# Router gating weights: sigmoid taken directly from the affinity PSUM bank in place of silu divided by affinity

A Trainium2 kernel in raw Bass, reviewed for correctness before it was run.

## The reference

~~~python
import numpy as np
import jax
import jax.numpy as jnp
def _softmax(x, axis=-1):
    return jax.nn.softmax(x, axis=axis)
def _gelu(x):
    return jax.nn.gelu(x, approximate=True)
def _silu(x):
    return jax.nn.silu(x)
def _sigmoid(x):
    return jax.nn.sigmoid(x)
def _layernorm(x, axis=-1, eps=1e-05):
    m = jnp.mean(x, axis=axis, keepdims=True)
    v = jnp.var(x, axis=axis, keepdims=True)
    return (x - m) / jnp.sqrt(v + eps)
def _scatter_add(tgt, idx, src, axis=0):
    return tgt.at[idx].add(src)
def _segment_sum(src, seg, n):
    return jax.ops.segment_sum(src, seg, n)
kernel_name = 'mk_macaron_d1_jaxref_r8_663ae5'
def setup_inputs(seed: int=0):
    np.random.seed(seed)
    _w = jnp.asarray
    def _L0_attn_setup():
        import jax, jax.numpy as jnp
        import numpy as np
        import math
        DIM_EMB = 128
        DIM_QK = 128
        DIM_V = 128
        NORM_FACT = 1.0 / math.sqrt(DIM_EMB)
        key = jax.random.key(seed)
        k0, k1, k2, k3 = jax.random.split(key, 4)
        x = jax.random.normal(k0, (4, 512, DIM_EMB), dtype=jnp.float32)
        s = 1.0 / math.sqrt(DIM_EMB)
        Wq = jax.random.uniform(k1, (DIM_QK, DIM_EMB), jnp.float32, -s, s)
        Wk = jax.random.uniform(k2, (DIM_QK, DIM_EMB), jnp.float32, -s, s)
        Wv = jax.random.uniform(k3, (DIM_V, DIM_EMB), jnp.float32, -s, s)
        return {'x': x, 'Wq': Wq, 'Wk': Wk, 'Wv': Wv}
    _L0_attn_in = _L0_attn_setup()
    def _L0_ffn_setup():
        import jax, jax.numpy as jnp
        import numpy as np
        TOP_K = 8
        key = jax.random.key(seed)
        ks = jax.random.split(key, 6)
        B, S, D, F, E = (2, 128, 128, 64, 64)
        x = jax.random.normal(ks[0], (B, S, D), dtype=jnp.float32)
        centroids = jax.random.normal(ks[1], (E, D), dtype=jnp.float32) * 0.05
        expert_biases = jnp.zeros((E,), dtype=jnp.float32)
        Ws_up = jax.random.normal(ks[2], (D, F), dtype=jnp.float32) / np.sqrt(D)
        Ws_down = jax.random.normal(ks[3], (F, D), dtype=jnp.float32) / np.sqrt(F)
        W_up = jax.random.normal(ks[4], (E, D, F), dtype=jnp.float32) / np.sqrt(D)
        W_down = jax.random.normal(ks[5], (E, F, D), dtype=jnp.float32) / np.sqrt(F)
        return {'x': x, 'centroids': centroids, 'expert_biases': expert_biases, 'Ws_up': Ws_up, 'Ws_down': Ws_down, 'W_up': W_up, 'W_down': W_down}
    _L0_ffn_in = _L0_ffn_setup()
    _d = {'L0_attn_x': _L0_attn_in['x'], 'L0_attn_Wq': _L0_attn_in['Wq'], 'L0_attn_Wk': _L0_attn_in['Wk'], 'L0_attn_Wv': _L0_attn_in['Wv'], 'L0_ffn_centroids': _L0_ffn_in['centroids'], 'L0_ffn_expert_biases': _L0_ffn_in['expert_biases'], 'L0_ffn_Ws_up': _L0_ffn_in['Ws_up'], 'L0_ffn_Ws_down': _L0_ffn_in['Ws_down'], 'L0_ffn_W_up': _L0_ffn_in['W_up'], 'L0_ffn_W_down': _L0_ffn_in['W_down']}
    _x0 = _d['L0_attn_x']
    _d['L0_attn_x'] = jax.random.normal(jax.random.fold_in(jax.random.key(seed), 1), (1, 2048, 128), dtype=_x0.dtype)
    del _x0
    return _d
def reference(L0_attn_x, L0_attn_Wq, L0_attn_Wk, L0_attn_Wv, L0_ffn_centroids, L0_ffn_expert_biases, L0_ffn_Ws_up, L0_ffn_Ws_down, L0_ffn_W_up, L0_ffn_W_down):
    def _L0_attn_ref(x, Wq, Wk, Wv):
        import jax, jax.numpy as jnp
        import numpy as np
        import math
        DIM_EMB = 128
        DIM_QK = 128
        DIM_V = 128
        NORM_FACT = 1.0 / math.sqrt(DIM_EMB)
        q = jnp.einsum('bne,de->bnd', x, Wq)
        k = jnp.einsum('bne,de->bnd', x, Wk)
        v = jnp.einsum('bne,de->bnd', x, Wv)
        logits = jnp.einsum('bnd,bmd->bnm', q, k)
        score = jax.nn.softmax(logits, axis=-1) * NORM_FACT
        att = jnp.einsum('bnm,bmv->bnv', score, v)
        return att
    def _L0_ffn_ref(x, centroids, expert_biases, Ws_up, Ws_down, W_up, W_down):
        import jax, jax.numpy as jnp
        import numpy as np
        TOP_K = 8
        B, S, D = x.shape
        E = centroids.shape[0]
        T = B * S
        xf = x.reshape(T, D)
        shared = jax.nn.silu(xf @ Ws_up) @ Ws_down
        aff = xf @ centroids.T
        biased = aff + expert_biases
        _, idx = jax.lax.top_k(biased, TOP_K)
        sel = jnp.take_along_axis(aff, idx, axis=1)
        w = jax.nn.sigmoid(sel)
        w = w / (jnp.sum(w, axis=-1, keepdims=True) + 1e-08)
        cw = jnp.zeros((T, E), dtype=x.dtype).at[jnp.arange(T)[:, None], idx].add(w)
        h = jax.nn.silu(jnp.einsum('td,edf->etf', xf, W_up))
        y = jnp.einsum('etf,efd->etd', h, W_down)
        routed = jnp.einsum('etd,te->td', y, cw)
        return (shared + routed).reshape(B, S, D)
    x = L0_attn_x
    x = x + 0.5 * _L0_ffn_ref(_layernorm(x, axis=-1), L0_ffn_centroids, L0_ffn_expert_biases, L0_ffn_Ws_up, L0_ffn_Ws_down, L0_ffn_W_up, L0_ffn_W_down)
    x = x + _L0_attn_ref(_layernorm(x, axis=-1), L0_attn_Wq, L0_attn_Wk, L0_attn_Wv)
    x = x + 0.5 * _L0_ffn_ref(_layernorm(x, axis=-1), L0_ffn_centroids, L0_ffn_expert_biases, L0_ffn_Ws_up, L0_ffn_Ws_down, L0_ffn_W_up, L0_ffn_W_down)
    return x
_drawn_inputs = setup_inputs
def setup_inputs(seed=0):
    import zlib
    import numpy as np
    out = dict(_drawn_inputs(seed))
    spreads = {'L0_ffn_expert_biases': (0.0, 0.1)}
    factors = {}
    for name, (base, spread) in spreads.items():
        noise = np.random.default_rng([zlib.crc32(name.encode()), seed]).standard_normal(out[name].shape)
        drawn = base * np.exp(spread * noise) if base else spread * noise
        out[name] = jnp.asarray(drawn.astype(out[name].dtype))
    for name, factor in factors.items():
        out[name] = (out[name] * factor).astype(out[name].dtype)
    return out
~~~

## The kernel before

This version passed the check below.

Parts that the change does not touch are left out, as marked.

~~~python
import itertools
from contextlib import ExitStack
import concourse.bass as bass
from concourse import mybir
F32 = mybir.dt.float32
F32R = mybir.dt.float32r
ALU = mybir.AluOpType
ACT = mybir.ActivationFunctionType
AX = mybir.AxisListType.X
P = 128
CH = 512
TPC = CH // P
EPS = 1e-5
TOP = 8
LAG = 4
NG, NGP = 3, 5
NH = 4
NB = 6
EARLY = 4
STORE = 30
GT = 2
PRE = 8
LEAD = 2
T_XT, T_AFF = 12, 13
SHARE = (0, 0, 1, 7)
LOWEST = -3.4e38
TINY = 1e-15
def macaron_kernel(nc, x_d, wup_d, wdn_d, wsup_d, wsdn_d, cent_d, bias_d, wq_d, wk_d, wv_d, gates_d, out_d):
    T, D = x_d.shape
    E = cent_d.shape[1]
    F = wsup_d.shape[1]
    assert D == P and 2 * F == P and 2 * E == P and T % CH == 0
    NT = T // P
    NCH = T // CH
    PAIRS = E // 2
    UNITS = PAIRS + 1
    NQ = NT // GT
    GW = GT * P
    KB = T // CH
    NORM = 1.0 / float(D) ** 0.5
    NR = 4
    WP = 8
    PW = E * F // WP
    x_v = x_d.rearrange("(t p) d -> p t d", p=P)
    out_v = out_d.rearrange("(t p) d -> p t d", p=P)
    with ExitStack() as ctx:
        def sb(name, shape, dt=F32, stack=ctx):
            return stack.enter_context(nc.sbuf_tensor(name, shape, dt))
        def sem(name):
            return ctx.enter_context(nc.semaphore(name))
        x = sb("x", [P, NT, D])
        ident = sb("ident", [P, P])
        spread = sb("spread", [P, E], F32R)
        wup = [sb("wup_hi", [P, E * F], F32R), sb("wup_lo", [P, E * F], F32R)]
        wdn = [sb("wdn_hi", [P, PAIRS, D], F32R), sb("wdn_lo", [P, PAIRS, D], F32R)]
        early = ctx.enter_context(ExitStack())
        xnT_b = [sb("xnT_hi_b", [P, 2, CH], F32R, early)]
        xn_b, _ = sb("xn_b", [P, TPC, D], F32, early), sb("gap_b", [P, CH], F32, early)
        xnT_b.append(sb("xnT_lo_b", [P, 2, CH], F32R, early))
        biased_b, aff_b = sb("biased_b", [P, TPC, E], F32, early), sb("aff_b", [P, TPC, E], F32, early)
        early.close()
        qT = [sb("qT_hi", [P, T], F32R), sb("qT_lo", [P, T], F32R)]
        kT = [sb("kT_hi", [P, T], F32R), sb("kT_lo", [P, T], F32R)]
        v = [sb("v_hi", [P, NT, D], F32R), sb("v_lo", [P, NT, D], F32R)]
        SM = E + F + 2 * D
        small = [sb("small_hi", [P, SM], F32R), sb("small_lo", [P, SM], F32R)]
        wsdn = [sb("wsdn_hi", [F, D], F32R), sb("wsdn_lo", [F, D], F32R)]
        bias = sb("bias", [P, E])
        mhalf = sb("mhalf", [P, TPC])
        eps = sb("eps", [P, 6])
        cen = [s[:, 0:E] for s in small]
        wsup = [s[:, E:E + F] for s in small]
        wv, wqk = ([s[:, E + F + i * D:E + F + (i + 1) * D] for s in small] for i in range(2))
        LOADED = E + F + D
        cwT = sb("cwT", [P, CH], F32R)
        stat = sb("stat", [P, 2, TPC, 6])
        mv = sb("mv", [P, 2, TPC, 2])
        rs = sb("rs", [P, 2, 4, TPC])
        rec = sb("rec", [P, TPC, E])
        sil = sb("sil", [P, TPC, E])
        rest = sb("rest", [P, TPC, E])
        top = sb("top", [P, TPC, TOP])
        wsum = sb("wsum", [P, 2, TPC])
        cw2 = sb("cw2", [P, TPC, 2 * E])
        ffn = ctx.enter_context(ExitStack())
        sel = sb("sel", [P, EARLY, 2, F], F32R, ffn)
        gates = sb("gates", [E, CH], F32, ffn)
        wide = sb("wide", [P, NB, CH], F32, ffn)
        xnT_a = [sb("xnT_hi_a", [P, 2, CH], F32R, ffn), sb("xnT_lo_a", [P, 2, CH], F32R, ffn)]
        xn_a = sb("xn_a", [P, TPC, D], F32, ffn)
        biased_a, aff_a = sb("biased_a", [P, TPC, E], F32, ffn), sb("aff_a", [P, TPC, E], F32, ffn)
        gated = sb("gated", [P, NG, CH], F32, ffn)
        with ExitStack() as first:
            raw = sb("raw", [P, NR, PW], F32, first)
        gap = sb("gap", [P, 2, CH], F32, ffn)
        yT = sb("yT", [P, CH], F32, ffn)
        xn2 = sb("xn2", [P, TPC, D], F32, ffn)
        with ExitStack() as first:
            raws = sb("raws", [P, E + F + 3 * D], F32, first)
            rawd = sb("rawd", [F, D], F32, first)
        gpart = [sb("gpart_hi", [P, NGP, CH], F32R, ffn), sb("gpart_lo", [P, NGP, CH], F32R, ffn)]
        ffn.close()
        xnT, xn = [xnT_a, xnT_b], [xn_a, xn_b]
        biased, aff = [biased_a, biased_b], [aff_a, aff_b]
        pT = [sb("pT_hi", [P, 2, NT, GW], F32R), sb("pT_lo", [P, 2, NT, GW], F32R)]
        prow = sb("prow", [P, T])
        pmax = sb("pmax", [P, KB])
        nmax = sb("nmax", [P, 2])
        psums = sb("psums", [P, NT, KB])
        pinv = sb("pinv", [P, 2, GT, 2])
        oT = [sb("oT_hi", [P, GW], F32R), sb("oT_lo", [P, GW], F32R)]
        bank = [ctx.enter_context(nc.psum_tensor(f"bank{i}", [P, CH], F32)) for i in range(4)]
        lrow = ctx.enter_context(nc.psum_tensor("lrow", [P, 4 * CH], F32))
        hid = [lrow[:, i * CH:(i + 1) * CH] for i in range(NH)]
        gate = [bank[3][:, :], bank[1][:, :]]
        yacc = [bank[0], bank[1]]
        mp, mq = bank[2], bank[3]
        tb, ob = [bank[2], bank[3]], [bank[0], bank[1]]
        s_eps = sem("eps_made")
        s_x = [sem(f"x_in{c}") for c in range(NCH)]
        s_small, s_bias = sem("small_in"), sem("bias_in")
        s_raw = [sem(f"raw_in{i}") for i in range(NR)]
        s_out = sem("out_stored")
        s_pool = sem("pool_step")
        s_id, s_spread = sem("ident_made"), sem("spread_made")
        s_wh, s_wl = sem("small_hi_made"), sem("small_lo_made")
        s_whi = sem("weight_piece_hi")
        s_w = sem("weight_piece_split")
        s_sel = sem("sel_piece_made")
        s_gates, s_gout = sem("gates_copied"), sem("gates_stored")
        s_wide = [sem(f"gates_spread{i}") for i in range(NB)]
        s_hid, s_gate = sem("hidden_ready"), sem("gate_ready")
        s_silu, s_gated = sem("silu_done"), sem("gated_done")
        s_ghi, s_glo, s_glop = sem("gated_hi_done"), sem("gated_lo_done_dve"), sem("gated_lo_done_pool")
        s_down = sem("down_done")
        s_dve = sem("dve_step")
        p_st, p_rs, p_xn, p_xT, p_hi, p_lo = (sem("p_" + n) for n in ("stats", "rstd", "xn", "xT", "hi", "lo"))
        p_aff, p_affs, p_bias, p_max, p_sil, p_top, p_w, p_inv, p_cw, p_cwT, p_cwr = (
            sem("p_" + n) for n in ("aff", "aff_read", "biased", "max", "sil", "top", "w", "inv", "cw", "cwT", "cwT_read"))
        e_y, e_yT, e_x, e_st, e_rs, e_xn, e_xT, e_hi, e_lo = (
            sem("e_" + n) for n in ("y", "yT", "x", "stats", "rstd", "xn", "xT", "hi", "lo"))
        e_pr, e_prhi, e_prlo = sem("e_proj"), sem("e_proj_hi"), sem("e_proj_lo")
        e_vhi, e_v = sem("e_value_hi"), sem("e_value_lo")
        w_T, w_hi, w_lo, w_A, w_Ahi, w_Alo = (sem("w_" + n) for n in ("turned", "turned_hi", "turned_lo", "qk", "qk_hi", "qk_lo"))
        a_l, a_mx, a_exp, a_t, a_thi, a_tlo = (sem("a_" + n) for n in ("logits", "max", "exp", "pT", "pT_hi", "pT_lo"))
        a_o, a_oc, a_ol, a_oT, a_x = (sem("a_" + n) for n in ("o", "o_hi", "o_lo", "oT", "x"))
        wqT = [qT[h][:, 0:D] for h in range(2)]
        wkT = [qT[h][:, D:2 * D] for h in range(2)]
        def chunk(parts, c):
            return [a[:, c * CH:(c + 1) * CH] for a in parts]
        def proj_bank(c):
            return bank[0][:, :] if c == NCH - 1 else mq[:, :]
        def values(c, h):
            return v[h][:, c * TPC:(c + 1) * TPC, :]
# ... lines 155 to 170 left out
        def wait_low(eng, U):
            pool = on_pool(U % UNITS)
            eng.wait_ge(s_glop if pool else s_glo, lows(U, pool))
        def flat(t):
            return t[:, :, :].rearrange("p t d -> p (t d)")
        def gated_at(U):
# ... lines 177 to 194 left out
        def _(sp):
# ... lines 196 to 201 left out
            sp.dma_start(rawd[:, :], wsdn_d).then_inc(s_small, 16)
            sp.dma_start(bias[:, :], bias_d.partition_broadcast(P)).then_inc(s_bias, 16)
            def load_piece(k):
                if k >= NR:
# ... lines 206 to 238 left out
            sp.wait_ge(s_out, 16 * NCH)
        @block.gpsimd
        def _(pool):
            steps = [0]
            def link(ins):
                steps[0] += 1
                ins.then_inc(s_pool, 1)
                pool.wait_ge(s_pool, steps[0])
            def rstd(k, n, stats, done):
                pool.wait_ge(stats, n + 1)
                ve, y = (rs[:, k, i, :] for i in range(2))
                link(nc.gpsimd.tensor_scalar(ve, mv[:, k, :, 1], EPS, None, ALU.add))
                nc.gpsimd.tensor_tensor(y, ve, mhalf[:, :], ALU.pow).then_inc(done, 1)
            def piece_lo(k):
                pool.wait_ge(s_whi, k + 1)
                nc.gpsimd.tensor_tensor(piece(k, 1), raw[:, k % NR, :], piece(k, 0).bitcast(F32), ALU.subtract).then_inc(s_w, 1)
            def weights(n):
                pool.wait_ge(p_sil, n + 1)
                pool.wait_ge(p_top, n + 1)
                link(nc.gpsimd.tensor_tensor(rec[:, :, :], rec[:, :, :], sil[:, :, :], ALU.mult))
                nc.gpsimd.tensor_tensor(rec[:, :, :], rec[:, :, :], rest[:, :, :], ALU.mult).then_inc(p_w, 1)
            def normed_weights(n):
                pool.wait_ge(p_inv, n + 1)
                inv = wsum[:, 1, :].unsqueeze(2).to_broadcast([P, TPC, E])
                nc.gpsimd.tensor_tensor(cw2[:, :, 0:E], rec[:, :, :], inv, ALU.mult).then_inc(p_cw, 1)
            def value_parts(c):
                pool.wait_ge(e_xn, TPC * (c + 1))
                nc.gpsimd.tensor_copy(values(c, 0), xn2[:, :, :]).then_inc(e_vhi, 1)
                pool.wait_ge(e_vhi, c + 1)
                nc.gpsimd.tensor_tensor(values(c, 1), xn2[:, :, :], values(c, 0).bitcast(F32), ALU.subtract).then_inc(e_v, 1)
            nc.gpsimd.memset(eps[:, 0:1], EPS).then_inc(s_eps, 1)
            link(nc.gpsimd.memset(ident[:, :], 0.0))
            nc.gpsimd.affine_select(out=ident[:, :], in_=ident[:, :], compare_op=ALU.not_equal, fill=1.0,
                                    base=0, pattern=[[-1, P]], channel_multiplier=1).then_inc(s_id, 1)
            link(nc.gpsimd.memset(mhalf[:, :], -0.5))
            for f in range(2):
                for c in range(NCH):
# ... lines 276 to 281 left out
                    for u in range(UNITS):
                        if on_pool(u):
                            low_part(nc.gpsimd, n * UNITS + u).then_inc(s_glop, 1)
                        if n == 0 and u % 2 == 0 and PRE + u // 2 < 2 * WP:
                            piece_lo(PRE + u // 2)
# ... lines 287 to 300 left out
        def _(act):
            def silu_unit(u, n):
                U = n * UNITS + u
                m = P if u else F
                act.wait_ge(s_hid, U + 1)
                dst = hid[U % NH]
                if early_unit(u, n):
                    if nth_gated(u, n) > NB:
                        act.wait_ge(s_gated, nth_gated(u, n) - NB)
                    dst = wide[:, slot_of(u, n), :]
                nc.scalar.activation(dst[0:m, :], hid[U % NH][0:m, :], ACT.Silu).then_inc(s_silu, 1)
            def hi_unit(u, n):
                U = n * UNITS + u
                m = P if u else F
                if u:
                    act.wait_ge(s_gated, nth_gated(u, n))
                else:
                    act.wait_ge(s_silu, U + 1)
                if U >= NGP:
                    act.wait_ge(s_down, U - NGP + 1)
                nc.scalar.copy(gpart[0][0:m, U % NGP, :], gated_at(U)[0:m, :]).then_inc(s_ghi, 1)
            def pro_hi(n):
                act.wait_ge(p_xT, n + 1)
                nc.scalar.copy(xnT[n // NCH][0][:, n % 2, :], mp[:, :]).then_inc(p_hi, 1)
            def pro_sil(n):
                act.wait_ge(p_affs, n + 1)
                nc.scalar.activation(sil[:, :, :], aff[n // NCH][:, :, :], ACT.Silu).then_inc(p_sil, 1)
            def pro_cwT(n):
                act.wait_ge(p_cwT, n + 1)
                if n % NCH == 0:
                    nc.scalar.copy(cwT[:, :], mp[:, :]).then_inc(p_cwr, 1)
                if n:
                    act.wait_ge(s_gout, 16 * n)
                nc.scalar.copy(gates[:, :], mp[0:E, :]).then_inc(s_gates, 1)
            def epi_y(n):
                act.wait_ge(s_down, (n + 1) * UNITS)
                if n:
                    act.wait_ge(e_yT, n)
                nc.scalar.mul(yT[:, :], yacc[n % 2][:, :], 0.5).then_inc(e_y, 1)
            def last_rms():
                act.wait_ge(s_eps, 1)
                nc.scalar.activation(eps[:, 4:5], eps[:, 0:1], ACT.Sqrt)
                act.wait_ge(e_st, NCH)
                nc.scalar.activation(rs[:, 1, 0, :], mv[:, 1, :, 1], ACT.Sqrt, bias=eps[:, 0:1]).then_inc(e_rs, 1)
                nc.scalar.activation(eps[:, 5:6], eps[:, 0:1], ACT.Exp)
            def epi_hi(c):
                act.wait_ge(e_xT, c + 1)
                nc.scalar.copy(chunk(kT, c)[0], mq[:, :]).then_inc(e_hi, 1)
            def epi_proj_hi(c):
                act.wait_ge(e_pr, c + 1)
                nc.scalar.copy(chunk(qT, c)[0], proj_bank(c)).then_inc(e_prhi, 1)
            def turned_hi():
                act.wait_ge(w_T, 1)
                nc.scalar.copy(qT[0][:, 0:2 * D], bank[1][:, 0:2 * D]).then_inc(w_hi, 1)
            def qk_hi():
                act.wait_ge(w_A, 1)
                nc.scalar.copy(wqk[0], bank[1][:, 2 * D:3 * D]).then_inc(w_Ahi, 1)
            def piece_hi(k):
                act.wait_ge(s_raw[k % NR], 16 * (k // NR + 1))
                nc.scalar.copy(piece(k, 0), raw[:, k % NR, :]).then_inc(s_whi, 1)
            def make_sel():
                cols = spread[:, 0:2 * EARLY].bitcast(F32).rearrange("p (i e) -> p i e", e=2)
                nc.scalar.copy(sel[:, :, :, :], cols.unsqueeze(3).to_broadcast([P, EARLY, 2, F])).then_inc(s_sel, 1)
            act.wait_ge(s_small, 16 * 6)
            nc.scalar.copy(small[0][:, 0:LOADED], raws[:, 0:LOADED]).then_inc(s_wh, 1)
            nc.scalar.copy(wsdn[0][:, :], rawd[:, :]).then_inc(s_wh, 1)
            act.wait_ge(s_spread, 1)
            make_sel()
            for f in range(2):
                for c in range(NCH):
# ... lines 371 to 382 left out
                            turned_hi()
                            pro_cwT(n)
                    for u in range(UNITS):
                        if c or u >= LEAD:
                            silu_unit(u, n)
                        if n == 0 and u % 2 == 0 and PRE + u // 2 < 2 * WP:
                            piece_hi(PRE + u // 2)
                        if u or c:
                            hi_unit(*((u - 1, n) if u else (UNITS - 1, n - 1)))
                        if c + 1 < NCH:
                            if u == 9:
                                pro_hi(n + 1)
                            if u == 15:
                                pro_sil(n + 1)
                            if u == 25:
                                pro_cwT(n + 1)
                        if c:
                            if u == 5:
                                epi_y(n - 1)
                            if f == 0 and u == 21:
                                epi_hi(c - 1)
                            if f == 0 and u == 25:
                                epi_proj_hi(c - 1)
                        if n == 0 and u == 10:
                            qk_hi()
# ... lines 408 to 413 left out
                if f == 0:
                    def exp_bank(t, j):
                        if j == 0:
                            act.wait_ge(a_mx, t + 1)
                        if t:
                            act.wait_ge(a_t, KB * (t - 1) + j + 1)
                        nc.scalar.activation(prow[:, j * CH:(j + 1) * CH], lrow[:, j * CH:(j + 1) * CH], ACT.Exp,
                                             bias=nmax[:, t % 2:t % 2 + 1], accum_out=psums[:, t, j:j + 1]).then_inc(a_exp, 1)
                    def turn_hi(t, q):
                        act.wait_ge(a_t, 4 * t + q + 1)
                        if t // GT >= 2 and t % GT == 0 and q == 0:
                            act.wait_ge(a_o, t // GT - 1)
                        nc.scalar.copy(pT[0][:, t // GT % 2, 4 * q:4 * q + 4, t % GT * P:(t % GT + 1) * P],
                                       tb[q % 2][:, :].rearrange("p (k n) -> p k n", n=P)).then_inc(a_thi, 1)
                    def o_copy(g):
                        act.wait_ge(a_o, g + 1)
                        if g:
                            act.wait_ge(a_oT, g)
                        nc.scalar.copy(oT[0][:, :], ob[g % 2][:, 0:GW]).then_inc(a_oc, 1)
                    for t in range(NT):
# ... lines 434 to 455 left out
        def _(dve):
            steps = [0]
            def link(ins):
                steps[0] += 1
                ins.then_inc(s_dve, 1)
                dve.wait_ge(s_dve, steps[0])
            def gate_unit(u, n):
                U = n * UNITS + u
# ... lines 464 to 472 left out
                else:
                    dve.wait_ge(s_wide[slot_of(u, n)], 32 * landed(u, n))
                    a, b = hid[U % NH], g
                nc.vector.tensor_tensor(gated_at(U), a, b, ALU.mult).then_inc(s_gated, 1)
            def lo_unit(u, n):
                if not on_pool(u):
# ... lines 479 to 488 left out
            def normed(k, n, c, dst, ready, done, tiles=range(TPC)):
                if 0 in tiles:
                    dve.wait_ge(ready, n + 1)
                    ve, y, t, r = (rs[:, k, i, :] for i in range(4))
                    link(nc.vector.tensor_tensor(t, y, ve, ALU.mult))
                    link(nc.vector.scalar_tensor_tensor(out=t, in0=t, scalar=-0.5, in1=y, op0=ALU.mult, op1=ALU.mult))
                    link(nc.vector.scalar_tensor_tensor(out=r, in0=t, scalar=1.5, in1=y, op0=ALU.add, op1=ALU.mult))
                for i in tiles:
                    nc.vector.tensor_scalar(dst[:, i, :], x[:, c * TPC + i, :], mv[:, k, i, 0:1],
                                            rs[:, k, 3, i:i + 1], ALU.subtract, ALU.mult).then_inc(done, 1)
            def last_normed():
                dve.wait_ge(e_rs, NCH)
                link(nc.vector.reciprocal(rs[:, 1, 3, :], rs[:, 1, 0, :]))
                for i in range(TPC):
                    nc.vector.tensor_scalar(xn2[:, i, :], x[:, NT - TPC + i, :], mv[:, 1, i, 0:1],
                                            rs[:, 1, 3, i:i + 1], ALU.subtract, ALU.mult).then_inc(e_xn, 1)
            def pro_lo(n):
                dve.wait_ge(p_hi, n + 1)
                hi, lo = (a[:, n % 2, :] for a in xnT[n // NCH])
                nc.vector.tensor_tensor(lo, mp[:, :], hi.bitcast(F32), ALU.subtract).then_inc(p_lo, 1)
            def bc(ap):
                return ap.unsqueeze(1).to_broadcast([P, TPC, E])
            def pro_aff(n, step):
                f = n // NCH
                ps = mp[:, 0:TPC * E].rearrange("p (t e) -> p t e", e=E)
                if step == 0:
                    dve.wait_ge(p_aff, n + 1)
                    link(nc.vector.tensor_scalar(rec[:, :, :], ps, 0.0, 2 * TINY, ALU.is_ge, ALU.mult))
                    nc.vector.scalar_tensor_tensor(out=aff[f][:, :, :], in0=ps, scalar=TINY, in1=rec[:, :, :],
                                                   op0=ALU.subtract, op1=ALU.add).then_inc(p_affs, 1)
                else:
                    nc.vector.tensor_tensor(biased[f][:, :, :], ps, bc(bias[:, :]), ALU.add).then_inc(p_bias, 1)
            def pro_top(n, step):
                b = biased[n // NCH]
                if step == 0:
                    dve.wait_ge(p_affs, n + 1)
                    nc.vector.reciprocal(rec[:, :, :], aff[n // NCH][:, :, :])
                if step == 1:
                    dve.wait_ge(p_bias, n + 1)
                    for i in range(TPC):
                        ins = nc.vector.max(top[:, i, :], b[:, i, :])
                    ins.then_inc(p_max, 1)
                if step == 2:
                    dve.wait_ge(p_max, n + 1)
                    for i in range(TPC):
                        ins = nc.vector.match_replace(rest[:, i, :], top[:, i, :], b[:, i, :], LOWEST)
                    link(ins)
                    nc.vector.tensor_tensor(rest[:, :, :], rest[:, :, :], b[:, :, :], ALU.not_equal).then_inc(p_top, 1)
            def first_weights(n):
                dve.wait_ge(p_sil, n + 1)
                dve.wait_ge(p_top, n + 1)
                link(nc.vector.tensor_tensor(rec[:, :, :], rec[:, :, :], sil[:, :, :], ALU.mult))
                nc.vector.tensor_tensor(rec[:, :, :], rec[:, :, :], rest[:, :, :], ALU.mult).then_inc(p_w, 1)
                pro_sum(n)
                dve.wait_ge(p_inv, n + 1)
                inv = wsum[:, 1, :].unsqueeze(2).to_broadcast([P, TPC, E])
                nc.vector.tensor_tensor(rest[:, :, :].bitcast(F32R), rec[:, :, :], inv, ALU.mult)
                link(nc.vector.tensor_tensor(cw2[:, :, 0:E], rec[:, :, :], inv, ALU.mult))
                nc.vector.tensor_tensor(cw2[:, :, E:2 * E], cw2[:, :, 0:E], rest[:, :, :], ALU.subtract).then_inc(p_cw, 1)
            def pro_sum(n):
                dve.wait_ge(p_w, n + 1)
                link(nc.vector.tensor_reduce(wsum[:, 0, :], rec[:, :, :], AX, ALU.add))
                link(nc.vector.tensor_scalar(wsum[:, 0, :], wsum[:, 0, :], 1e-8, None, ALU.add))
                nc.vector.reciprocal(wsum[:, 1, :], wsum[:, 0, :]).then_inc(p_inv, 1)
            def epi_x(n, c):
                dve.wait_ge(e_yT, n + 1)
                nc.vector.tensor_tensor(x[:, c * TPC:(c + 1) * TPC, :], x[:, c * TPC:(c + 1) * TPC, :],
                                        mq[:, :].rearrange("p (t d) -> p t d", d=D), ALU.add).then_inc(e_x, 1)
            def epi_lo(c):
                dve.wait_ge(e_hi, c + 1)
                hi, lo = chunk(kT, c)
                nc.vector.tensor_tensor(lo, mq[:, :], hi.bitcast(F32), ALU.subtract).then_inc(e_lo, 1)
            def epi_proj_lo(c):
                dve.wait_ge(e_prhi, c + 1)
                hi, lo = chunk(qT, c)
                nc.vector.tensor_tensor(lo, proj_bank(c), hi.bitcast(F32), ALU.subtract).then_inc(e_prlo, 1)
            def turned_lo():
                dve.wait_ge(w_hi, 1)
                nc.vector.tensor_tensor(qT[1][:, 0:2 * D], bank[1][:, 0:2 * D], qT[0][:, 0:2 * D].bitcast(F32), ALU.subtract).then_inc(w_lo, 1)
            def qk_lo():
                dve.wait_ge(w_Ahi, 1)
                nc.vector.tensor_tensor(wqk[1], bank[1][:, 2 * D:3 * D], wqk[0].bitcast(F32), ALU.subtract).then_inc(w_Alo, 1)
            def epi_stats(c):
                dve.wait_ge(e_x, c + 1)
# ... lines 573 to 576 left out
            def row_max(t):
                if t >= 2:
                    dve.wait_ge(a_exp, KB * (t - 1))
                nc.vector.tensor_reduce(nmax[:, t % 2:t % 2 + 1], pmax[:, :], AX, ALU.max, negate=True).then_inc(a_mx, 1)
            dve.wait_ge(s_x[0], 16)
            stats(0, 0, p_st)
            dve.wait_ge(s_id, 1)
            nc.vector.tensor_tensor(spread[:, :], ident[:, 0:E], ident[:, E:2 * E], ALU.add).then_inc(s_spread, 1)
            for f in range(2):
                for c in range(NCH):
                    n = f * NCH + c
                    if c == 0:
                        if f == 0:
                            normed(0, n, 0, xn[f], p_rs, p_xn)
                            dve.wait_ge(s_wh, 2)
                            for parts, whole, n_in in ((small, raws, LOADED), (wsdn, rawd, D)):
                                nc.vector.tensor_tensor(parts[1][:, 0:n_in], whole[:, 0:n_in], parts[0][:, 0:n_in].bitcast(F32),
                                                        ALU.subtract).then_inc(s_wl, 1)
                            dve.wait_ge(s_bias, 16)
                            pro_lo(n)
                            pro_aff(n, 0)
                            pro_aff(n, 1)
                            for step in range(3):
                                pro_top(n, step)
                            first_weights(n)
                    for u in range(UNITS):
                        gate_unit(u, n)
                        if n == 0 and u == 1:
                            turned_lo()
                        if u or c:
                            lo_unit(*((u - 1, n) if u else (UNITS - 1, n - 1)))
                        if c + 1 < NCH:
                            if u == 0:
                                if f == 0:
                                    dve.wait_ge(s_x[c + 1], 16)
                                raw_stats(0, c + 1, (0, 1))
                            if u == 2:
                                stats(0, c + 1, p_st, (2, 3))
                            if u == 5:
                                normed(0, n + 1, c + 1, xn[f], p_rs, p_xn, (0, 1))
                            if u == 6:
                                normed(0, n + 1, c + 1, xn[f], p_rs, p_xn, (2, 3))
                            if u == 9:
                                pro_lo(n + 1)
                            if u == 12:
                                pro_aff(n + 1, 0)
                            if u == 13:
                                pro_aff(n + 1, 1)
                            if u == 14:
                                pro_top(n + 1, 0)
                            if u == 15:
                                pro_top(n + 1, 1)
                            if u == 17:
                                pro_top(n + 1, 2)
                            if u == 20:
                                pro_sum(n + 1)
                        if c:
                            if u == 9:
                                epi_x(n - 1, c - 1)
                            if f == 0:
                                if u == 10:
                                    epi_stats(c - 1)
# ... lines 639 to 663 left out
                if f == 0:
                    def turn_lo(t, q):
# ... lines 666 to 669 left out
                        nc.vector.tensor_tensor(pT[1][at], tb[q % 2][:, :].rearrange("p (k n) -> p k n", n=P),
                                                pT[0][at].bitcast(F32), ALU.subtract).then_inc(a_tlo, 1)
                    def inverse(g):
                        link(nc.vector.tensor_reduce(pinv[:, g % 2, :, 0], psums[:, GT * g:GT * (g + 1), :], AX, ALU.add))
                        link(nc.vector.reciprocal(pinv[:, g % 2, :, 1], pinv[:, g % 2, :, 0]))
                        link(nc.vector.tensor_scalar(pinv[:, g % 2, :, 0], pinv[:, g % 2, :, 1], NORM, None, ALU.mult))
                    def lo_o(g):
                        dve.wait_ge(a_oc, g + 1)
                        if g:
                            dve.wait_ge(a_oT, g)
                        nc.vector.tensor_tensor(oT[1][:, :], ob[g % 2][:, 0:GW], oT[0][:, :].bitcast(F32), ALU.subtract).then_inc(a_ol, 1)
                    def add_o(g):
                        dve.wait_ge(a_oT, g + 1)
# ... lines 683 to 688 left out
                    for t in range(NT):
# ... lines 690 to 698 left out
                                    lo_o(t // GT - 2)
                        if t:
                            link(max_bank(t, KB - 1))
                            row_max(t)
                            turn_lo(t - 1, KB - 1)
                        if t % GT == 1 and t // GT >= 2:
                            add_o(t // GT - 2)
                        if t == T_XT - 2:
                            stats(0, 0, p_st)
                        if t == T_XT:
                            pro_lo(NCH)
                        if t == T_AFF:
                            pro_aff(NCH, 0)
                            pro_aff(NCH, 1)
                        if t > T_AFF:
                            pro_top(NCH, t - T_AFF - 1)
                    for j in range(KB):
                        turn_lo(NT - 1, j)
                        if j == 1:
                            pro_top(NCH, 2)
                    lo_o(NQ - 2)
                    first_weights(NCH)
                    add_o(NQ - 2)
                    lo_o(NQ - 1)
                    add_o(NQ - 1)
                    dve.wait_ge(a_x, NQ)
        @block.tensor
        def _(pe):
# ... lines 727 to 730 left out
            def up(u, n):
                U = n * UNITS + u
# ... lines 733 to 736 left out
                w = [a[:, (u - 1) * P:u * P] for a in wup] if u else wsup
                product(hid[U % NH][0:P if u else F, :], w, [a[:, n % 2, :] for a in xnT[n // NCH]]).then_inc(s_hid, 1)
            def spread_gate(u, n):
                if early_unit(u, n):
# ... lines 741 to 746 left out
                    if u == 2:
                        pe.wait_ge(*((a_x, NQ) if n else (w_lo, 1)))
                    one = sel[:, u - 1, :, :].rearrange("p e f -> p (e f)")
                    nc.tensor.matmul(gate[(u + 1) % 2], one, cwT[:, :], start=True, stop=True).then_inc(s_gate, 1)
            def down(u, n):
                U = n * UNITS + u
# ... lines 753 to 765 left out
                nc.tensor.matmul(y, w[0], g[0], start=False, stop=(u == UNITS - 1)).then_inc(s_down, 1)
            def turn(src, ps, done):
                for i in range(TPC):
                    ins = nc.tensor.transpose(ps[:, i * P:(i + 1) * P], src[:, i * P:(i + 1) * P], ident[:, :])
                ins.then_inc(done, 1)
            def turn_tiles(src, ps, ready, n, done):
                for i in range(TPC):
                    pe.wait_ge(ready, TPC * n + i + 1)
                    ins = nc.tensor.transpose(ps[:, i * P:(i + 1) * P], src[:, i, :], ident[:, :])
                ins.then_inc(done, 1)
            def pro_xT(n):
                if n:
                    pe.wait_ge(s_gates, n)
                turn_tiles(xn[n // NCH], mp, p_xn, n, p_xT)
            def pro_aff(n):
                pe.wait_ge(p_lo, n + 1)
                for i in range(TPC):
                    ins = product(mp[:, i * E:(i + 1) * E], [a[:, n % 2, i * P:(i + 1) * P] for a in xnT[n // NCH]], cen)
                ins.then_inc(p_aff, 1)
            def pro_cw(n):
                pe.wait_ge(p_cw, n + 1)
                if n % NCH == 0:
                    turn(flat(cw2), mp, p_cwT)
                else:
                    for i in range(TPC):
                        ins = nc.tensor.transpose(mp[0:E, i * P:(i + 1) * P], cw2[:, i, 0:E], ident[:, :])
                    ins.then_inc(p_cwT, 1)
            def epi_yT(n):
                pe.wait_ge(e_y, n + 1)
# ... lines 795 to 823 left out
            for f in range(2):
                for c in range(NCH):
# ... lines 826 to 834 left out
                    if c == 0:
                        pe.wait_ge(p_cwr, f + 1)
                    for u in range(UNITS):
                        if c or u >= LEAD:
# ... lines 839 to 878 left out
                if f == 0:
                    def turn_p(t, q):
# ... lines 881 to 885 left out
                        if q == 0 and t == T_AFF:
                            pe.wait_ge(p_bias, NCH + 1)
                        turn(prow[:, q * CH:(q + 1) * CH], tb[q % 2], a_t)
                    def weigh(g, ks):
# ... lines 890 to 942 left out
def kernel(L0_attn_x, L0_attn_Wq, L0_attn_Wk, L0_attn_Wv, L0_ffn_centroids, L0_ffn_expert_biases,
# ... lines 944 to 965 left out
    args = [nc.dram_tensor("in_" + n, a.shape, mybir.dt.from_np(a.dtype), kind="ExternalInput").ap() for n, a in arrays.items()]
    gates = nc.dram_tensor("gates_dram", (2 * (b * s // CH), e, CH), F32, kind="Internal").ap()
    out = nc.dram_tensor("out_dram", (b * s, d), F32, kind="ExternalOutput").ap()
# ... lines 969 to 972 left out
~~~

## The change

The change simplifies how the sigmoid gating weights of the expert router are made. Previously VectorE copied the affinities to SBUF nudged away from zero and took their reciprocal, which was then multiplied by ScalarE's Silu. Now ScalarE applies `ACT.Sigmoid` straight to the affinities in PSUM bank `mp`, once VectorE has made the biased copy, and the mask is applied in a single multiply. This drops the `aff` buffers, `TINY`, the semaphore `p_affs` and several VectorE and GpSimd instructions per chunk, while keeping the memory layout with placeholder tensors.

~~~diff
--- before.py
+++ after.py
@@ -23,9 +23,8 @@
 LEAD = 2
 T_XT, T_AFF = 12, 13
 SHARE = (0, 0, 1, 7)
 LOWEST = -3.4e38
-TINY = 1e-15
 def macaron_kernel(nc, x_d, wup_d, wdn_d, wsup_d, wsdn_d, cent_d, bias_d, wq_d, wk_d, wv_d, gates_d, out_d):
     T, D = x_d.shape
     E = cent_d.shape[1]
     F = wsup_d.shape[1]
@@ -56,9 +55,9 @@
         early = ctx.enter_context(ExitStack())
         xnT_b = [sb("xnT_hi_b", [P, 2, CH], F32R, early)]
         xn_b, _ = sb("xn_b", [P, TPC, D], F32, early), sb("gap_b", [P, CH], F32, early)
         xnT_b.append(sb("xnT_lo_b", [P, 2, CH], F32R, early))
-        biased_b, aff_b = sb("biased_b", [P, TPC, E], F32, early), sb("aff_b", [P, TPC, E], F32, early)
+        biased_b, _ = sb("biased_b", [P, TPC, E], F32, early), sb("free_b", [P, TPC, E], F32, early)
         early.close()
         qT = [sb("qT_hi", [P, T], F32R), sb("qT_lo", [P, T], F32R)]
         kT = [sb("kT_hi", [P, T], F32R), sb("kT_lo", [P, T], F32R)]
         v = [sb("v_hi", [P, NT, D], F32R), sb("v_lo", [P, NT, D], F32R)]
@@ -87,9 +86,9 @@
         gates = sb("gates", [E, CH], F32, ffn)
         wide = sb("wide", [P, NB, CH], F32, ffn)
         xnT_a = [sb("xnT_hi_a", [P, 2, CH], F32R, ffn), sb("xnT_lo_a", [P, 2, CH], F32R, ffn)]
         xn_a = sb("xn_a", [P, TPC, D], F32, ffn)
-        biased_a, aff_a = sb("biased_a", [P, TPC, E], F32, ffn), sb("aff_a", [P, TPC, E], F32, ffn)
+        biased_a, _ = sb("biased_a", [P, TPC, E], F32, ffn), sb("free_a", [P, TPC, E], F32, ffn)
         gated = sb("gated", [P, NG, CH], F32, ffn)
         with ExitStack() as first:
             raw = sb("raw", [P, NR, PW], F32, first)
         gap = sb("gap", [P, 2, CH], F32, ffn)
@@ -100,9 +99,9 @@
             rawd = sb("rawd", [F, D], F32, first)
         gpart = [sb("gpart_hi", [P, NGP, CH], F32R, ffn), sb("gpart_lo", [P, NGP, CH], F32R, ffn)]
         ffn.close()
         xnT, xn = [xnT_a, xnT_b], [xn_a, xn_b]
-        biased, aff = [biased_a, biased_b], [aff_a, aff_b]
+        biased = [biased_a, biased_b]
         pT = [sb("pT_hi", [P, 2, NT, GW], F32R), sb("pT_lo", [P, 2, NT, GW], F32R)]
         prow = sb("prow", [P, T])
         pmax = sb("pmax", [P, KB])
         nmax = sb("nmax", [P, 2])
@@ -134,10 +133,10 @@
         s_ghi, s_glo, s_glop = sem("gated_hi_done"), sem("gated_lo_done_dve"), sem("gated_lo_done_pool")
         s_down = sem("down_done")
         s_dve = sem("dve_step")
         p_st, p_rs, p_xn, p_xT, p_hi, p_lo = (sem("p_" + n) for n in ("stats", "rstd", "xn", "xT", "hi", "lo"))
-        p_aff, p_affs, p_bias, p_max, p_sil, p_top, p_w, p_inv, p_cw, p_cwT, p_cwr = (
-            sem("p_" + n) for n in ("aff", "aff_read", "biased", "max", "sil", "top", "w", "inv", "cw", "cwT", "cwT_read"))
+        p_aff, p_bias, p_max, p_sil, p_top, p_w, p_inv, p_cw, p_cwT, p_cwr = (
+            sem("p_" + n) for n in ("aff", "biased", "max", "sil", "top", "w", "inv", "cw", "cwT", "cwT_read"))
         e_y, e_yT, e_x, e_st, e_rs, e_xn, e_xT, e_hi, e_lo = (
             sem("e_" + n) for n in ("y", "yT", "x", "stats", "rstd", "xn", "xT", "hi", "lo"))
         e_pr, e_prhi, e_prlo = sem("e_proj"), sem("e_proj_hi"), sem("e_proj_lo")
         e_vhi, e_v = sem("e_value_hi"), sem("e_value_lo")
@@ -254,10 +253,9 @@
                 nc.gpsimd.tensor_tensor(piece(k, 1), raw[:, k % NR, :], piece(k, 0).bitcast(F32), ALU.subtract).then_inc(s_w, 1)
             def weights(n):
                 pool.wait_ge(p_sil, n + 1)
                 pool.wait_ge(p_top, n + 1)
-                link(nc.gpsimd.tensor_tensor(rec[:, :, :], rec[:, :, :], sil[:, :, :], ALU.mult))
-                nc.gpsimd.tensor_tensor(rec[:, :, :], rec[:, :, :], rest[:, :, :], ALU.mult).then_inc(p_w, 1)
+                nc.gpsimd.tensor_tensor(rec[:, :, :], sil[:, :, :], rest[:, :, :], ALU.mult).then_inc(p_w, 1)
             def normed_weights(n):
                 pool.wait_ge(p_inv, n + 1)
                 inv = wsum[:, 1, :].unsqueeze(2).to_broadcast([P, TPC, E])
                 nc.gpsimd.tensor_tensor(cw2[:, :, 0:E], rec[:, :, :], inv, ALU.mult).then_inc(p_cw, 1)
@@ -322,10 +320,10 @@
             def pro_hi(n):
                 act.wait_ge(p_xT, n + 1)
                 nc.scalar.copy(xnT[n // NCH][0][:, n % 2, :], mp[:, :]).then_inc(p_hi, 1)
             def pro_sil(n):
-                act.wait_ge(p_affs, n + 1)
-                nc.scalar.activation(sil[:, :, :], aff[n // NCH][:, :, :], ACT.Silu).then_inc(p_sil, 1)
+                act.wait_ge(p_bias, n + 1)
+                nc.scalar.activation(flat(sil), mp[:, 0:TPC * E], ACT.Sigmoid).then_inc(p_sil, 1)
             def pro_cwT(n):
                 act.wait_ge(p_cwT, n + 1)
                 if n % NCH == 0:
                     nc.scalar.copy(cwT[:, :], mp[:, :]).then_inc(p_cwr, 1)
@@ -391,9 +389,9 @@
                             hi_unit(*((u - 1, n) if u else (UNITS - 1, n - 1)))
                         if c + 1 < NCH:
                             if u == 9:
                                 pro_hi(n + 1)
-                            if u == 15:
+                            if u == 13:
                                 pro_sil(n + 1)
                             if u == 25:
                                 pro_cwT(n + 1)
                         if c:
@@ -507,23 +505,15 @@
                 hi, lo = (a[:, n % 2, :] for a in xnT[n // NCH])
                 nc.vector.tensor_tensor(lo, mp[:, :], hi.bitcast(F32), ALU.subtract).then_inc(p_lo, 1)
             def bc(ap):
                 return ap.unsqueeze(1).to_broadcast([P, TPC, E])
-            def pro_aff(n, step):
+            def pro_aff(n):
                 f = n // NCH
                 ps = mp[:, 0:TPC * E].rearrange("p (t e) -> p t e", e=E)
-                if step == 0:
-                    dve.wait_ge(p_aff, n + 1)
-                    link(nc.vector.tensor_scalar(rec[:, :, :], ps, 0.0, 2 * TINY, ALU.is_ge, ALU.mult))
-                    nc.vector.scalar_tensor_tensor(out=aff[f][:, :, :], in0=ps, scalar=TINY, in1=rec[:, :, :],
-                                                   op0=ALU.subtract, op1=ALU.add).then_inc(p_affs, 1)
-                else:
-                    nc.vector.tensor_tensor(biased[f][:, :, :], ps, bc(bias[:, :]), ALU.add).then_inc(p_bias, 1)
+                dve.wait_ge(p_aff, n + 1)
+                nc.vector.tensor_tensor(biased[f][:, :, :], ps, bc(bias[:, :]), ALU.add).then_inc(p_bias, 1)
             def pro_top(n, step):
                 b = biased[n // NCH]
-                if step == 0:
-                    dve.wait_ge(p_affs, n + 1)
-                    nc.vector.reciprocal(rec[:, :, :], aff[n // NCH][:, :, :])
                 if step == 1:
                     dve.wait_ge(p_bias, n + 1)
                     for i in range(TPC):
                         ins = nc.vector.max(top[:, i, :], b[:, i, :])
@@ -536,10 +526,9 @@
                     nc.vector.tensor_tensor(rest[:, :, :], rest[:, :, :], b[:, :, :], ALU.not_equal).then_inc(p_top, 1)
             def first_weights(n):
                 dve.wait_ge(p_sil, n + 1)
                 dve.wait_ge(p_top, n + 1)
-                link(nc.vector.tensor_tensor(rec[:, :, :], rec[:, :, :], sil[:, :, :], ALU.mult))
-                nc.vector.tensor_tensor(rec[:, :, :], rec[:, :, :], rest[:, :, :], ALU.mult).then_inc(p_w, 1)
+                nc.vector.tensor_tensor(rec[:, :, :], sil[:, :, :], rest[:, :, :], ALU.mult).then_inc(p_w, 1)
                 pro_sum(n)
                 dve.wait_ge(p_inv, n + 1)
                 inv = wsum[:, 1, :].unsqueeze(2).to_broadcast([P, TPC, E])
                 nc.vector.tensor_tensor(rest[:, :, :].bitcast(F32R), rec[:, :, :], inv, ALU.mult)
@@ -593,11 +582,10 @@
                                 nc.vector.tensor_tensor(parts[1][:, 0:n_in], whole[:, 0:n_in], parts[0][:, 0:n_in].bitcast(F32),
                                                         ALU.subtract).then_inc(s_wl, 1)
                             dve.wait_ge(s_bias, 16)
                             pro_lo(n)
-                            pro_aff(n, 0)
-                            pro_aff(n, 1)
-                            for step in range(3):
+                            pro_aff(n)
+                            for step in range(1, 3):
                                 pro_top(n, step)
                             first_weights(n)
                     for u in range(UNITS):
                         gate_unit(u, n)
@@ -618,13 +606,9 @@
                                 normed(0, n + 1, c + 1, xn[f], p_rs, p_xn, (2, 3))
                             if u == 9:
                                 pro_lo(n + 1)
                             if u == 12:
-                                pro_aff(n + 1, 0)
-                            if u == 13:
-                                pro_aff(n + 1, 1)
-                            if u == 14:
-                                pro_top(n + 1, 0)
+                                pro_aff(n + 1)
                             if u == 15:
                                 pro_top(n + 1, 1)
                             if u == 17:
                                 pro_top(n + 1, 2)
@@ -707,12 +691,11 @@
                             stats(0, 0, p_st)
                         if t == T_XT:
                             pro_lo(NCH)
                         if t == T_AFF:
-                            pro_aff(NCH, 0)
-                            pro_aff(NCH, 1)
-                        if t > T_AFF:
-                            pro_top(NCH, t - T_AFF - 1)
+                            pro_aff(NCH)
+                        if t == T_AFF + 2:
+                            pro_top(NCH, 1)
                     for j in range(KB):
                         turn_lo(NT - 1, j)
                         if j == 1:
                             pro_top(NCH, 2)
~~~

## The check

The check is the build for the chip, then a run in the instruction-level simulator with its race detector on. The run must end, and the outputs must be finite and agree with the reference within bounds. The ways it can end:

A. it passes
B. a data race: two accesses to the same memory (SBUF, PSUM or DRAM) that nothing orders, a PSUM bank conflict among them
C. a semaphore race: a wait that different increments can meet, or an increment or clear that is not ordered with a wait and can change what the wait sees
D. deadlock or hang: instructions wait on each other for ever, whether the build finds the cycle, the simulator stops, or the run times out
E. NaN or inf turns up in an output or on the way
F. wrong values: finite, but they differ from the reference by more than the check allows
G. a read of memory that was never written or still holds another tile's data, or an access out of bounds
H. the build refuses the kernel: no space, an operand or instruction that the hardware rules do not allow, or a check of the builder such as low-precision accumulation
I. the chip stops the program with an error

## The review, before the run

The main effect of the change is a new reader of a PSUM bank. `pro_sil` used to read the SBUF tensor `aff`. It now reads `mp[:, 0:TPC * E]`, which is `bank[2]`, after `act.wait_ge(p_bias, n + 1)`. Every later writer of that bank must therefore wait for ScalarE as well as VectorE.

**Chunks inside an FFN pass, and n = 0.** VectorE's `pro_aff` reads `mp` and raises `p_bias`, and ScalarE reads afterwards, so the two engines do not meet in the bank. The next writer shown is PE's `pro_cw`, behind `pe.wait_ge(p_cw, n + 1)`. `p_cw` follows `p_inv`, then `p_w`, and `weights` and `first_weights` both wait on `p_sil`. This is safe.

**The prologue of chunk NCH, run inside attention.** Here `tb = [bank[2], bank[3]]`, so `mp` is also `tb[0]`, the bank that receives the transposed probabilities.
- VectorE runs `pro_aff(NCH)` at t = 13.
- PE then resumes with `if q == 0 and t == T_AFF: pe.wait_ge(p_bias, NCH + 1)` and `turn(prow[...], tb[q % 2], a_t)`.
- That guard was enough while VectorE was the bank's only reader. `p_bias` now releases two parties at once: PE to overwrite `bank[2]` with tile 13, and ScalarE to read the affinities from it.
- `turn_p` has no visible wait on `p_sil`, and the diff adds none.

The ScalarE call for NCH is in omitted lines that the diff does not touch. It would be harmless only before `exp_bank(13, 0)`, because PE needs that chunk of `prow` before turning it. That spot would stall the exponentials on `p_bias` and force activation table switches in mid-attention. A place after the last Exp is far more natural, since the old call read SBUF and could run late.
- At any such late place, tiles 13, 14 and 15 have gone or are going through `bank[2]` with q = 0 and q = 2.
- After the last exponential, `turn_p(15, 2)` can write while the sigmoid reads.
- After `turn_hi(15, 3)`, VectorE's `turn_lo(15, 2)` may still be reading the bank. The Trainium skill's PSUM page counts two engines reading one bank and quadrant together as a collision.
- Only a very late call would be fully ordered. It would then take the sigmoid of probabilities and give wrong gates.

**Other buffers.**
- `sil`: rewritten after `p_bias(n+1)`. VectorE has passed `pro_sum(n)`, hence `p_w(n)`, by then. Safe.
- `rec`: GpSimd's next write comes after `p_sil(n+1)`. That chain runs back through `p_aff`, `p_lo`, `p_xT`, `s_gates` and `p_cw(n)`, so `normed_weights(n)` has finished. Safe.
- `rest`: rewritten by `pro_top` step 2, after `pro_sum(n)` has waited on `p_w(n)` and, for the later uses in `first_weights`, after the wait on `p_max(n+1)`. Safe.
- `biased_b`: same address as before, and for n = NCH the same time. The `free_a` and `free_b` tensors keep the layout.

**Counts.** `p_bias`, `p_sil`, `p_max`, `p_top` and `p_w` each still rise once per chunk. `p_affs` is gone from every visible wait. `pro_top(NCH, 1)` stays at t = 15, and step 2 stays in the tail. Removing a `link` also removes its increment, so step counts agree.

**Deadlock.** ScalarE's wait at u = 13 is on VectorE work at u = 12. That needs PE's affinity product, which does not depend on later ScalarE units in the visible code. No cycle was found.

**Numerics and shapes.** `flat(sil)` and `mp[:, 0:256]` have the same (t, e) order. Sigmoid matches the reference more directly than silu times reciprocal, and has no division near zero. The mask is 0 or 1. An fp32 PSUM source is legal for ScalarE.

**Least trusted place.** `pe.wait_ge(p_bias, NCH + 1)` in `turn_p`, against the new PSUM read in `pro_sil(NCH)`.

A 9%, B 73%, C 1%, D 2%, E 1%, F 12%, G 1%, H 1%, I 0%.

Forecast: B

## The result

The version failed with a data race.

~~~text
PsumBankConflict: PSUM bank conflict (core 0): Activation READ(bank2) and the earlier DVE READ(bank2) both use PSUM bank 2, partitions 0-31, and nothing orders them: the earlier instruction is DVE instruction #572 and engine Activation is only synchronized with DVE instructions through #566. Two engines may not access one 2048-byte PSUM bank within the same 32-partition quadrant at the same time, reads included and whether or not their bytes overlap (here partitions 0-127 on DVE and 0-127 on Activation): the bank is one single-ported RAM per partition and the hardware does not arbitrate. On trn2 the NEFF runs to completion and NRT reports TRAINIUM_NC_ERROR_TYPE_PSUM_COLLISION (NRT_EXEC_COMPLETED_WITH_ERR, code 1004), a colliding read can return corrupted data and a colliding Activation or DVE write is mostly dropped; measured for every pairing of a PE write, an Activation read or write and a DVE read or write in one block, clean across quadrants and across banks. Order the two with a semaphore wait, or put them on different banks. (neuron-cc's scheduler fences such pairs, in a pass concourse does not run; Tile serializes the accesses to each PSUM bank.)
Prior Instruction I-4374 : DVE TensorTensor wait:S[a_pT_hi]>=63 out=[dt.float32r@pT_lo_set+6272:[[8192, 128], [256, 4], [1, 128]]] in=[dt.float32@bank2_set:[[512, 128], [1, 512]], dt.float32@pT_hi_set+6272:[[8192, 128], [256, 4], [1, 128]]] op=AluOpType.subtract  update:S[a_pT_lo]++1
Current Instruction I-2402 : ACT Activation wait:S[p_biased]>=5 out=[dt.float32@sil_set:[[256, 128], [1, 256]]] in=[dt.float32@bank2_set:[[512, 128], [1, 256]], 0, 1, 0] func=ActivationFunctionType.Sigmoid  update:S[p_sil]++1
~~~

## The repair

A later version passed the same check. Against the failing version:

~~~diff
--- before.py
+++ after.py
@@ -50,19 +50,19 @@
         x = sb("x", [P, NT, D])
         ident = sb("ident", [P, P])
         spread = sb("spread", [P, E], F32R)
         wup = [sb("wup_hi", [P, E * F], F32R), sb("wup_lo", [P, E * F], F32R)]
         wdn = [sb("wdn_hi", [P, PAIRS, D], F32R), sb("wdn_lo", [P, PAIRS, D], F32R)]
         early = ctx.enter_context(ExitStack())
         xnT_b = [sb("xnT_hi_b", [P, 2, CH], F32R, early)]
         xn_b, _ = sb("xn_b", [P, TPC, D], F32, early), sb("gap_b", [P, CH], F32, early)
         xnT_b.append(sb("xnT_lo_b", [P, 2, CH], F32R, early))
-        biased_b, _ = sb("biased_b", [P, TPC, E], F32, early), sb("free_b", [P, TPC, E], F32, early)
+        biased_b, aff_b = sb("biased_b", [P, TPC, E], F32, early), sb("aff_b", [P, TPC, E], F32, early)
         early.close()
         qT = [sb("qT_hi", [P, T], F32R), sb("qT_lo", [P, T], F32R)]
         kT = [sb("kT_hi", [P, T], F32R), sb("kT_lo", [P, T], F32R)]
         v = [sb("v_hi", [P, NT, D], F32R), sb("v_lo", [P, NT, D], F32R)]
         SM = E + F + 2 * D
         small = [sb("small_hi", [P, SM], F32R), sb("small_lo", [P, SM], F32R)]
         wsdn = [sb("wsdn_hi", [F, D], F32R), sb("wsdn_lo", [F, D], F32R)]
         bias = sb("bias", [P, E])
         mhalf = sb("mhalf", [P, TPC])
@@ -316,19 +316,20 @@
                     act.wait_ge(s_silu, U + 1)
                 if U >= NGP:
                     act.wait_ge(s_down, U - NGP + 1)
                 nc.scalar.copy(gpart[0][0:m, U % NGP, :], gated_at(U)[0:m, :]).then_inc(s_ghi, 1)
             def pro_hi(n):
                 act.wait_ge(p_xT, n + 1)
                 nc.scalar.copy(xnT[n // NCH][0][:, n % 2, :], mp[:, :]).then_inc(p_hi, 1)
             def pro_sil(n):
                 act.wait_ge(p_bias, n + 1)
-                nc.scalar.activation(flat(sil), mp[:, 0:TPC * E], ACT.Sigmoid).then_inc(p_sil, 1)
+                src = flat(aff_b) if n == NCH else mp[:, 0:TPC * E]
+                nc.scalar.activation(flat(sil), src, ACT.Sigmoid).then_inc(p_sil, 1)
             def pro_cwT(n):
                 act.wait_ge(p_cwT, n + 1)
                 if n % NCH == 0:
                     nc.scalar.copy(cwT[:, :], mp[:, :]).then_inc(p_cwr, 1)
                 if n:
                     act.wait_ge(s_gout, 16 * n)
                 nc.scalar.copy(gates[:, :], mp[0:E, :]).then_inc(s_gates, 1)
             def epi_y(n):
                 act.wait_ge(s_down, (n + 1) * UNITS)
@@ -504,18 +505,20 @@
                 dve.wait_ge(p_hi, n + 1)
                 hi, lo = (a[:, n % 2, :] for a in xnT[n // NCH])
                 nc.vector.tensor_tensor(lo, mp[:, :], hi.bitcast(F32), ALU.subtract).then_inc(p_lo, 1)
             def bc(ap):
                 return ap.unsqueeze(1).to_broadcast([P, TPC, E])
             def pro_aff(n):
                 f = n // NCH
                 ps = mp[:, 0:TPC * E].rearrange("p (t e) -> p t e", e=E)
                 dve.wait_ge(p_aff, n + 1)
+                if n == NCH:
+                    nc.vector.tensor_copy(aff_b[:, :, :], ps)
                 nc.vector.tensor_tensor(biased[f][:, :, :], ps, bc(bias[:, :]), ALU.add).then_inc(p_bias, 1)
             def pro_top(n, step):
                 b = biased[n // NCH]
                 if step == 1:
                     dve.wait_ge(p_bias, n + 1)
                     for i in range(TPC):
                         ins = nc.vector.max(top[:, i, :], b[:, i, :])
                     ins.then_inc(p_max, 1)
                 if step == 2:
~~~

## Which parts matter

Each of these was run through the same check:

- only the part of the repair at lines 59 to 59 (from `biased_b, _ = sb("biased_b", [P, TPC, E], F32, early), sb("free_b", [P`) of the failing version: failed with a data race, as before
- the repair without its part at lines 325 to 325 (from `nc.scalar.activation(flat(sil), mp[:, 0:TPC * E], ACT.Sigmoid).then_in`) of the failing version: failed with a data race, as before
- the repair without its part at lines 513 to 513 (from `nc.vector.tensor_tensor(biased[f][:, :, :], ps, bc(bias[:, :]), ALU.ad`) of the failing version: read memory that it had not written, or went out of bounds ("RuntimeError: Attempt to read data for sbuf tensor aff_b (id: 18) accessed memory that's potentially conflicting with /   - qT_lo (line 47, ")

## Why

**The fault.** `pro_sil` used to read the SBUF tensor `aff`, so it could run late. After the change it reads `mp[:, 0:TPC * E]`, which is `bank[2]`, behind only `act.wait_ge(p_bias, n + 1)`. For n = NCH = 4, `bank[2]` is also `tb[0]`, which receives the transposed exponentials for q = 0 and q = 2.

**The two instructions.** The ACT instruction waits on `S[p_biased]>=5`, so n = 4: it is `pro_sil(NCH)`. The DVE instruction waits on `S[a_pT_hi]>=63`. With four steps per tile, 63 = 4·15 + 2 + 1, so it is `turn_lo(15, 2)`. Its output offset agrees: 4096 (`t // GT % 2` = 1) + 8·256 (`4 * q`) + 128 (`t % GT` = 1) = 6272.

**The missing order.** `p_bias` reaches 5 in `pro_aff(NCH)`, at t = `T_AFF` = 13, long before `turn_lo(15, 2)`. The tool knows of order only through DVE #566, while the reader is #572. In the tail, DVE issues `turn_lo(15, 1)`, then `pro_top(NCH, 2)` with four `match_replace` and one `not_equal`, then `turn_lo(15, 2)`. Six steps separate the two `turn_lo` calls, so #566 fits `turn_lo(15, 1)`. Such an order would reach ACT through PE waits in lines left out, so this is a fit and not a proof. Nothing orders ACT after `turn_lo(15, 2)`.

**The data was lost as well.** PE waits for `p_bias` at `q == 0 and t == T_AFF` and then turns tile 13 into `tb[0]`. DVE's wait for the 63rd `a_thi` shows that `turn_hi(15, 2)` had finished before the sigmoid ran, and so had the transpose into `bank[2]` that it copied. ACT waits for `a_t` in each `turn_hi`, so those PE writes are ordered before the sigmoid. The bank therefore held exponentials of tile 15, not affinities. A wait on `a_tlo` would have removed this report and left wrong gates for the first chunk of the second FFN (not run).

**The repair.** In `pro_aff`, for n = NCH, `nc.vector.tensor_copy(aff_b[:, :, :], ps)` saves the affinities ahead of the instruction that raises `p_bias`. That is before PE may overwrite the bank. In `pro_sil`, `src = flat(aff_b) if n == NCH else ...` makes the late sigmoid read that copy. That call then leaves `bank[2]` alone and gets the right values, so this is a cure and not a silencing.

**What the part runs decide.** The declaration of `aff_b` alone still races; it gives a name to space that was held as `free_b`. Without the new `pro_sil` source, the race remains. Without the copy, the read of `aff_b` is refused as conflicting with `qT_lo`, whose memory overlaps the early tensors after `early.close()`. The selection and the copy are both needed, and the declaration gives them a target.

**Not at fault.** The switch to `ACT.Sigmoid`, the single mask multiply, the move from u = 15 to u = 13, and the direct read of `mp` for other n all remain in the passing version.

**Not settled.** The exact line of the `pro_sil(NCH)` call is left out. The run stopped at the first conflict, so the size of the wrong result was not seen.

## On a chip

Yes. The Trainium skill's PSUM page says that a ScalarE read and a VectorE read of one bank and quadrant at the same time raise the collision error (status 1004) and mostly return wrong data, which here could also spoil `pT_lo`. Even if the two reads missed each other, the code shows that the bank already held exponentials, so the gates of that chunk would be wrong; this was not run on a chip.

## The review in hindsight

The review was right. The deciding step was to notice that `mp` is also `tb[0]` and that `p_bias` "now releases two parties at once". It also named the pair that the tool reported: "VectorE's `turn_lo(15, 2)` may still be reading the bank."

There are two small flaws. The place it trusted least named the right read, in `pro_sil(NCH)`, but set it against the PE wait in `turn_p`, that is, a race with PE's writes. The run shows those writes already ordered before the sigmoid, because ACT had passed `turn_hi(15, 2)`; the open pair was ACT against DVE.

It also noted that at any late place the tiles "have gone or are going through `bank[2]`", but it spelled out wrong gates for another case alone: "Only a very late call would be fully ordered. It would then take the sigmoid of probabilities". The overwrite held at the racing place too. The guard at `t == T_AFF` lets PE reuse the bank as soon as `p_bias` is raised, so any call after `turn_hi(13, 0)` reads something else. The race and the wrong values were two effects of one cause.

## What to carry to other kernels

When a reader moves from an SBUF copy to the PSUM bank itself, list every later use of that bank under all its names, and check that each release now waits for the new reader. Do this for every call site: here the other chunks were safe, and only the one that runs inside attention failed. Ask separately whether the data is still in the bank when the reader runs, because a wait that orders two reads does not bring back overwritten values. Two reads by different engines also need an order if they share a bank and quadrant.
